# A change to a kernel

A Trainium2 kernel in raw Bass. Each change is traced through the code before it is run; then its result is given, and at the end why.

## The inputs

The reference program's inputs, by name, type and shape:

~~~text
x: float32 [12500, 128]
src: int32 [412500]
dst: int32 [412500]
edge_attr_32: float32 [412500, 32]
edge_weight: float32 [412500]
L0_gnn_w_in: float32 [128, 64]
L0_gnn_b_in: float32 [64]
L0_gnn_w_f1: float32 [32, 64]
L0_gnn_b_f1: float32 [64]
L0_gnn_w_f2: float32 [64, 64]
L0_gnn_b_f2: float32 [64]
L0_gnn_w_o1: float32 [64, 128]
L0_gnn_b_o1: float32 [128]
L0_gnn_w_o2: float32 [128, 128]
L0_gnn_b_o2: float32 [128]
L1_gnn_W: float32 [128, 128]
L1_gnn_b: float32 [128]
L1_gnn_gamma: float32 [128]
L1_gnn_beta: float32 [128]
~~~

## The kernel

This version passes the check below. Parts that the changes do not touch are left out, as marked.

~~~python
from contextlib import ExitStack
import concourse.bass as bass
from concourse import mybir
F32 = mybir.dt.float32
BF16 = mybir.dt.bfloat16
I32 = mybir.dt.int32
U32 = mybir.dt.uint32
F16 = mybir.dt.float16
ALU = mybir.AluOpType
ACT = mybir.ActivationFunctionType
AX = mybir.AxisListType
P = 128
N, E = 12500, 412500
D, F, R = 128, 64, 32
J = 8
# ... lines 16 to 48 left out
NBK = HI
BT = 36
# ... lines 51 to 56 left out
SEG = (13, 8)
# ... lines 58 to 64 left out
HA, HB = 13, 8
HG = 32
# ... lines 67 to 70 left out
def free(g):
    return g + 1
# ... lines 73 to 109 left out
class Memory:
    def __init__(self, nc, ctx):
# ... lines 112 to 138 left out
        self.ps = ctx.enter_context(nc.psum_tensor("ps", [P, 8, 512], F32))
# ... lines 140 to 144 left out
        self.hi16 = self.big[:, 22128:23792].bitcast(BF16)
        self.hb16 = self.big[:, 23792:25456].bitcast(BF16)
        self.work = self.big[:, 16128:16128 + WORK]
# ... lines 148 to 169 left out
        self.iota_w = view(P, P)
# ... lines 171 to 195 left out
def zero_table(eng, table, width, zeros, done):
    flat = table.rearrange("(p r) d -> p (r d)", p=P)
    per = NT * width // P // 3
    for t in range(3):
        n = per // ZERO_COLS
        eng.dma_start(flat[:, t * per:(t + 1) * per].rearrange("p (n c) -> p n c", n=n),
                      zeros[:, :].unsqueeze(1).to_broadcast([P, n, ZERO_COLS])).then_inc(done, 16)
# ... lines 203 to 210 left out
def setup_stages(nc, m, io):
    ps, work = m.ps, m.work
# ... lines 213 to 232 left out
    hot = m.arena[:, 8192:8192 + (HA + HB) * HG * J // 2].bitcast(BF16)
    hot_a = hot[:, 0:HA * HG * J].rearrange("p (g a j) -> p g a j", a=HA, j=J)
    hot_b = hot[:, HA * HG * J:].rearrange("p (g b j) -> p g b j", b=HB, j=J)
# ... lines 236 to 268 left out
    with ExitStack() as ctx:
# ... lines 270 to 318 left out
        def _(act):
# ... lines 320 to 329 left out
            act.dma_start(m.bin_s.rearrange("o (t d) -> o t d", t=B),
                          io["b_in"].rearrange("(o i d) -> o i d", o=1, i=1).to_broadcast([1, B, F])).then_inc(s_w, 16)
            act.dma_start(b2_f, io["b_f2"].rearrange("(o d) -> o d", o=1).to_broadcast([3, F])).then_inc(s_b2in, 16)
            act.dma_start(m.bo1_s[:, :], io["b_o1"].rearrange("(p o) -> p o", o=1)).then_inc(s_w, 16)
            act.dma_start(m.bo2_s[:, :], io["b_o2"].rearrange("(o d) -> o d", o=1).to_broadcast([NP, D])).then_inc(s_w, 16)
# ... lines 335 to 342 left out
            def stage(before, here, after):
                if here and not (isinstance(here[0], int) and here[0] + 2 >= NB):
# ... lines 345 to 377 left out
        def _(pool):
# ... lines 379 to 385 left out
            nc.gpsimd.iota(m.iota_w[:, :], [[1, P]], base=0, channel_multiplier=0,
# ... lines 387 to 415 left out
        def _(pe):
# ... lines 417 to 433 left out
            for c in range(GC):
                t = pe.matmul(psM[:, c * P:(c + 1) * P], lim[:, c:c + 1].to_broadcast([P, P]), m.ident[:, :],
# ... lines 436 to 445 left out
            def count_digits(k):
                pe.wait_ge(s_hot, ready(k, 0))
                for g in range(HG):
                    mm = pe.matmul(psB, hot[:, HA * J * g:HA * J * (g + 1)], hot[:, HA * HG * J + HB * J * g:HA * HG * J + HB * J * (g + 1)], start=False, stop=False,
# ... lines 450 to 481 left out
        def _(dve):
# ... lines 483 to 510 left out
            nc.vector.tensor_reduce(tile_min, v, AX.X, ALU.min).then_inc(s_tile, 1)
            nc.vector.tensor_reduce(tile_max, v, AX.X, ALU.max).then_inc(s_tile, 1)
            nc.vector.tensor_copy(mid, fg["dst"].rearrange("p (n e) -> p n e", e=CHUNK)[:, :, CHUNK // 2]).then_inc(s_tile, 1)
            dve.wait_ge(s_tile, 3)
            nc.vector.tensor_reduce(lim[:, 0:GC], tile_min.rearrange("p (c t) -> p c t", c=GC), AX.X, ALU.min).then_inc(s_lim, 1)
            nc.vector.tensor_reduce(lim[:, GC:2 * GC], tile_max.rearrange("p (c t) -> p c t", c=GC), AX.X,
                                    ALU.max).then_inc(s_lim, 1)
            for edge, off in zip((tile_min, tile_max), tile_off):
                nc.vector.tensor_tensor(off.rearrange("p (k t) -> p k t", t=TILES), edge.rearrange("p (k t) -> p k t", t=TILES),
                                        mid.unsqueeze(2).to_broadcast([P, 8, TILES]), ALU.subtract).then_inc(s_tile, 1)
# ... lines 521 to 523 left out
            for t, (w, n) in enumerate(FIRST):
                nc.vector.tensor_scalar(strays[:, 0, t, :], tile_off[0].rearrange("p (k t) -> p t k", t=TILES)[:, t, :],
                                        float(w), float(NT), ALU.is_lt, ALU.mult)
                last = nc.vector.tensor_scalar(strays[:, 1, t, :], tile_off[1].rearrange("p (k t) -> p t k", t=TILES)[:, t, :],
                                               float(w + n - 1), float(NT), ALU.is_gt, ALU.mult)
# ... lines 529 to 534 left out
            nc.vector.tensor_reduce(widest, spans, AX.X, ALU.max).then_inc(s_lim, 1)
# ... lines 536 to 543 left out
            nc.vector.tensor_copy(m.hi16, hi_int).then_inc(s_dig, 1)
# ... lines 545 to 553 left out
            nc.vector.tensor_scalar(m.stat, m.hi16, float(BROWS), None, ALU.mult).then_inc(s_dig, 1)
            dve.wait_ge(s_own, 5)
            nc.vector.tensor_scalar(own, m.iota_w[:, 0:J], pid[:, 1:2], None, ALU.is_equal)
            nc.vector.tensor_scalar(fold_up, m.iota_w[:, 0:HA], pid[:, 2:3], None, ALU.is_equal).then_inc(s_own, 1)
            nc.vector.tensor_scalar(pid[:, 3:4], pid[:, 2:3], 1.0, None, ALU.subtract).then_inc(s_own, 1)
            dve.wait_ge(s_own, 7)
            nc.vector.scalar_tensor_tensor(fold, m.iota_w[:, 0:HA], pid[:, 3:4], fold_up, ALU.is_equal,
                                           ALU.subtract).then_inc(s_fold, 1)
            nc.vector.tensor_scalar(inner, pid[0:HA, 0:1], float(HA - 1), None, ALU.is_lt)
            nc.vector.tensor_scalar(extra, pid[0:HA, 0:1], float(HA - 1), float(HPADS), ALU.is_ge, ALU.mult).then_inc(s_fold, 1)
            dve.wait_ge(s_dig, 6)
            def count_buckets(t):
                nc.vector.tensor_tensor(diag, psB.rearrange("p (b j) -> p b j", b=HB),
                                        own[0:HA * J, :].unsqueeze(1).to_broadcast([HA * J, HB, J]), ALU.mult).then_inc(s_count, 1)
                dve.wait_ge(s_count, 2 * t + 1)
                nc.vector.tensor_reduce(per_b[:, HB * t:HB * t + HB], diag, AX.X, ALU.add).then_inc(s_count, 1)
            def digit_hots(k):
# ... lines 571 to 577 left out
                for a in range(HA):
                    nc.vector.tensor_scalar(hot_a[:, :, a, :], m.hi16[:, cols].rearrange("p (g j) -> p g j", j=J), float(HB * a), None, ALU.is_ge)
# ... lines 580 to 582 left out
            hi_of = m.hi16.rearrange("p (g j) -> p g j", j=J)
            rank_of = m.stat.rearrange("p (g j) -> p g j", j=J)
            half = GPAD // 2
            def mark_twins(n):
                d, part = n % (J - 1) + 1, slice(half * (n // (J - 1)), half * (n // (J - 1)) + half)
                same = twins[:, 0:half * (J - d)].rearrange("p (g j) -> p g j", g=half)
                dve.wait_ge(s_twin, 2 * n)
                nc.vector.tensor_tensor(same, hi_of[:, part, d:J], hi_of[:, part, 0:J - d], ALU.is_equal).then_inc(s_twin, 1)
                dve.wait_ge(s_twin, 2 * n + 1)
                nc.vector.tensor_tensor(rank_of[:, part, d:J], rank_of[:, part, d:J], same, ALU.add).then_inc(s_twin, 1)
# ... lines 593 to 616 left out
            nc.vector.tensor_scalar(b2_row, b2_high, m.ident[0:3, 0:1], None, ALU.mult).then_inc(s_b2, 1)
# ... lines 618 to 621 left out
            nc.vector.scalar_tensor_tensor(b2_row, b2_mid, m.ident[0:3, 1:2], b2_row, ALU.mult, ALU.add).then_inc(s_b2, 1)
            dve.wait_ge(s_b2, 6)
            for j in range(J):
                nc.vector.scalar_tensor_tensor(m.b2_s[:, F * j:F * j + F], b2_low, m.ident[0:3, 2:3], b2_row,
                                               ALU.mult, ALU.add).then_inc(s_b2, 1)
# ... lines 627 to 632 left out
            lead = start[:, :, 0].unsqueeze(2).to_broadcast([1, NBT, GB])
# ... lines 634 to 638 left out
            nc.vector.tensor_scalar(bounds[:, 0:DENSE], bounds[:, 0:DENSE], 0.0, float(NT), ALU.is_lt, ALU.mult).then_inc(s_bound, 1)
            dve.wait_ge(s_bound, 3)
            nc.vector.tensor_reduce(limits[:, 0:1], bounds, AX.X, ALU.max)
            nc.vector.tensor_reduce(limits[:, 1:2], psS[0:1, 0:P], AX.X, ALU.max).then_inc(s_bound, 1)
# ... lines 643 to 646 left out
            nc.vector.tensor_scalar(cnt, psN, -1.0, None, ALU.mult).then_inc(s_broken, 1)
# ... lines 648 to 656 left out
            nc.vector.tensor_scalar(short, short, inner, None, ALU.mult).then_inc(s_broken, 1)
            dve.wait_ge(s_broken, 8)
            nc.vector.tensor_reduce(worst, broken, AX.X, ALU.max).then_inc(s_broken, 1)
            dve.wait_ge(s_folded, 2)
            nc.vector.tensor_scalar(limits[:, 2:3], psV, float(NT), None, ALU.mult).then_inc(s_bound, 1)
            dve.wait_ge(s_bound, 5)
            dve.wait_ge(s_split, 2 * NB + 2)
            nc.vector.tensor_scalar(m.negwin[:, :], m.base_bc[:, :], work[:, 5950:5951], -1.0, ALU.add, ALU.mult).then_inc(s_bc, 1)
            nc.vector.tensor_reduce(flag_f, limits, AX.X, ALU.max).then_inc(s_fl, 1)
# ... lines 666 to 670 left out
        for t in range(3):
            body(3 * i + t, t, i)
    for b in range(NBK - NBK % 3, NBK):
        body(b, b % 3, b // 3)
def bucket_rows(b):
    return BT if isinstance(b, int) and b == NBK - 1 else REST
def slot_of(part, here):
    return (here[1] - SEG_FROM[part[0]]) % 2
def staged_parts(eng, n, stage):
    def near(g):
        return [(k, k % 2, k // 2) if 0 <= k < n else None for k in (g - 1, g, g + 1)]
    def part(g):
        for phase, at in enumerate(SEG_FROM):
            if at <= g <= at + NBK - 1:
                return phase, g - at
        return None
    def loop(a, z):
        with eng.Fori(0, (z - a) // 2) as i:
            for c in (a, a + 1):
                at = part(a)
                stage(*[(2 * i + k, k % 2, i + k // 2) for k in (c - 1, c, c + 1)],
                      (at[0], 2 * i + c - SEG_FROM[at[0]]) if at else None)
    def alone(g):
        stage(*near(g), part(g))
    alone(-1)
    alone(0)
    loop(1, SEG_FROM[0])
    alone(SEG_FROM[0])
    loop(SEG_FROM[0] + 1, SEG_FROM[0] + NBK - 1)
    alone(SEG_FROM[0] + NBK - 1)
    alone(SEG_FROM[1])
    loop(SEG_FROM[1] + 1, SEG_FROM[1] + NBK - 1)
    alone(SEG_FROM[1] + NBK - 1)
    loop(SEG_FROM[1] + NBK, n - 2)
    for g in (n - 2, n - 1, n):
        alone(g)
def filter_layer(nc, m, io):
    sems = filter_stages(nc, m, io)
    nc.clear_and_free_semaphores(sems)
    nc.all_engine_barrier()
def filter_stages(nc, m, io):
    ps, work = m.ps, m.work
    def slots(at, width, n=2):
        return [work[:, at + width * s:at + width * s + width] for s in range(n)]
    attr = slots(0, J * R)
    weight = slots(512, J)
    hwin = [v.bitcast(BF16) for v in slots(528, 3 * F // 2)]
    drow = [v[0:2, :].bitcast(BF16) for v in slots(720, GE // 2)]
    attrT = work[:, 1744:2000]
    log1p = work[:, 2000:2512]
    relu = work[:, 2512:3024]
    hid = slots(3024, 512)
    pick = [v.bitcast(BF16) for v in slots(4048, J * P // 2)]
    weighed = work[:, 5072:5584]
    hot = work[:, 5584:5584 + NBK * J // 2].bitcast(BF16).rearrange("p (h j) -> p h j", j=J)
    msg = work[:, 7664:8176]
# ... lines 727 to 734 stand in the diff
    count = slots(11576, 1)
    degrow = m.arena[0:1, :]
    seg = [m.xs_wide[:, SEG[0] * MROW // 2 * t:SEG[0] * MROW // 2 * (t + 1)].bitcast(BF16).rearrange("p (r c) -> p r c", c=MROW)
           for t in range(2)]
    seg_hot = m.xs_wide[:, 2522:2522 + P * SEG[0] // 2].bitcast(BF16)
    seg_low = m.xs_wide[:, 3354:3362].bitcast(BF16)
    seg_small = m.xs_wide[:, 3362:3362 + F]
    seg_agg = [m.xs_wide[:, 3426 + F * t:3426 + F * t + F] for t in range(2)]
    node_early = m.xs_wide[:, 3554:3554 + P * BT // 2].bitcast(BF16).rearrange("p (n r) -> p n r", r=BT)
    bucket = [m.arena[:, BT * MROW // 2 * t:BT * MROW // 2 * (t + 1)].bitcast(BF16).rearrange("p (r c) -> p r c", c=MROW)
              for t in range(3)]
    node_hot = [v.bitcast(BF16) for v in slots(0, P * BT // 2, 3)]
    node_of = work[:, 6912:9216].bitcast(BF16).rearrange("p (n r) -> p n r", r=BT)
    low_bits = [v.bitcast(BF16) for v in slots(9216, BT // 2, 3)]
    sums = slots(9280, 3 * F, 3)
    small = slots(9856, F, 3)
    agg = slots(10048, F, 3)
    before_rest = slots(10240, 2 * F, 3)
    first_parts = slots(10624, F, 3)
    e_attr, e_weight = attr, weight
    e_srow = [v[0:2, :].bitcast(BF16) for v in slots(544, GE // 2)]
    e_attrT = work[:, 2832:3088]
    e_log1p = work[:, 3088:3600]
    e_relu = work[:, 3600:4112]
    e_hid = slots(4112, 512)
    gidx = [v.bitcast(U32) for v in slots(11788, J)]
    grow = slots(5136, J * F)
    one_lo = work[:, 6160:6672].bitcast(BF16)
    one_hi = work[:, 6672:6672 + 396].bitcast(BF16)
    same = [v.bitcast(BF16) for v in slots(7136, J * P // 2)]
    e_weighed = work[:, 8160:8672]
    e_msg = work[:, 8672:9184]
    parts = [v.bitcast(BF16) for v in slots(9184, 3 * J * F // 2)]
    summed = slots(10720, J * F)
    e_sidx = [v.bitcast(U32) for v in slots(11744, J)]
    earlier = slots(11760, J)
    first = work[:, 11776:11776 + J]
    dst_i = work[:, 2592:2592 + J].bitcast(I32)
    lo_i = work[:, 2600:2600 + J].bitcast(I32)
    hi_i = work[:, 2608:2608 + J].bitcast(I32)
    lo_f = work[:, 2616:2616 + J]
    hi_f = work[:, 2624:2624 + J]
    NHI = NT // P
    deg_hl = work[0:NHI, 8160:8160 + P]
    tabs = work[0:NP, 0:K * B * F].rearrange("p (k n) -> p k n", k=K)
    half_sum = [work[0:NP, 1024 + 256 * t:1280 + 256 * t] for t in range(3)]
    ps_deg = ps[0:1, 0, 0:P]
    ps_seg = ps[:, 0, P:P + 3 * F]
    ps_hid = ps[:, 1, :]
    ps_filt = ps[:, 2, :]
# ... lines 785 to 790 stand in the diff
    e_ps_sum = ps[:, 4, :]
    e_ps_src = ps[:, 5:7, :].rearrange("p a b -> p (a b)")
    e_ps_dst = ps[:, 7, :]
    sems = []
    with ExitStack() as ctx:
        def sem(name):
            sems.append(nc.alloc_semaphore(name="filter_" + name))
            return sems[-1]
        edges_in = [sem("edges_loaded0"), sem("edges_loaded1")]
        window_in = [sem("window_loaded0"), sem("window_loaded1")]
        gathered = [sem("rows_gathered0"), sem("rows_gathered1")]
        scattered = m.scattered
        attr_turned, attr_copied, hid_made, ln_made, hid_done = (
            sem("attr_turned"), sem("attr_copied"), sem("hid_made"), sem("ln_made"), sem("hid_done"))
        act_steps, window_turn = sem("act_steps"), sem("window_turn")
        src_out, dst_out, same_done, far_done, pick_done = (
            sem("src_broadcast"), sem("dst_broadcast"), sem("same_done"), sem("far_done"), sem("pick_done"))
        filt_made, row_picked, weighed_done, msg_done = (
            sem("filter_made"), sem("rows_picked"), sem("weighed_done"), sem("msg_done"))
        high_done, rest_done, mid_done, low_done = sem("high_done"), sem("rest_done"), sem("mid_done"), sem("low_done")
        sum_made, sum_copied, first_done, idx_done = (
            sem("sum_made"), sem("sum_copied"), sem("first_done"), sem("idx_done"))
        hot_done, prefix_made, rank_mul, rank_done, total_made = (
            sem("rank_hots"), sem("prefix_made"), sem("rank_products"), sem("rank_done"), sem("total_made"))
        hots_added, holes_put, deg_zeroed = sem("rank_hots_added"), sem("holes_put"), sem("deg_zeroed")
        deg_turned, deg_added, gidx_done, pool_turn = (
            sem("deg_turned"), sem("deg_added"), sem("gidx_done"), sem("pool_turn"))
        digits, onehots, deg_counted, deg_stored = (
            sem("dst_digits"), sem("onehots_done"), sem("deg_counted"), sem("deg_stored"))
        deg_final, tables_put, srcT_done = sem("deg_final"), sem("tables_put"), sem("srcT_done")
        bucket_in = [sem(f"bucket_loaded{t}") for t in range(3)]
        parts_in, parts_out = [sem(f"parts_loaded{t}") for t in range(3)], [sem("parts_stored0"), sem("parts_stored1")]
        seg_in = [sem("segment_loaded0"), sem("segment_loaded1")]
        seg_seen = sem("segment_seen")
        seg_lows, seg_hots, seg_summed, seg_halves, seg_folded = (
            sem("segment_lows"), sem("segment_hots"), sem("segment_summed"), sem("segment_halves"), sem("segment_folded"))
        x_back, parts_added = sem("x_loaded_again"), sem("parts_added")
        agg_out = [sem(f"agg_stored{t}") for t in range(3)]
        low_put, nodes_hot, bucket_summed, sums_out, halves, agg_done = (
            sem("low_bits"), sem("node_hots"), sem("bucket_summed"), sem("sums_copied"), sem("agg_halves"), sem("agg_done"))
        tabs_in, added_up, agg_put = sem("tables_in"), sem("tables_summed"), sem("agg_put")
        block = ctx.enter_context(nc.Block())
        def load_attr(sp, g, s, last):
            at = E - GE if last else g * GE
            sp.dma_start(attr[s], io["edge_attr"][bass.ds(at, GE), :].rearrange("(p j) r -> p (j r)", p=P)).then_inc(edges_in[s], 16)
        def load_weight(sp, g, s, last):
            at = E - GE if last else g * GE
            sp.dma_start(weight[s], io["edge_weight"][bass.ds(at, GE)].rearrange("(p j) -> p j", p=P)).then_inc(window_in[s], 16)
        def sync_windows(sp):
            def load_edges(g, s, last=False):
                load_attr(sp, g, s, last)
                sp.dma_start(drow[s], m.dst_hl[bass.ds(g, 1), :, :].rearrange("o t e -> (o t) e")).then_inc(edges_in[s], 16)
            def load_window(g, s, last=False):
                load_weight(sp, g, s, last)
                base = sp.value_load(m.base_i[0:1, bass.ds(g, 1)], min_val=0, max_val=N)
                sp.dma_start(hwin[s], m.h_parts[bass.ds(base, P), :]).then_inc(window_in[s], 16)
            def turn(k, s):
# ... lines 848 to 858 left out
            sp.dma_start(degrow.rearrange("o (n c) -> o n c", c=ZERO_COLS),
                         m.zeros[0:1, :].unsqueeze(1).to_broadcast([1, NT // ZERO_COLS, ZERO_COLS])).then_inc(deg_zeroed, 16)
# ... lines 861 to 865 left out
            def load_seg(phase, k, s):
                q = (NBK - 1) * phase + k
                if phase == 1 and isinstance(k, int) and k == 0:
                    sp.wait_ge(seg_summed, NBK)
                if not isinstance(k, int) or k >= 2:
# ... lines 871 to 923 left out
            def load_bucket(b, t):
                if isinstance(b, int) and b == NBK - 1:
# ... lines 926 to 936 left out
            def turn(b, t, i):
                if not isinstance(b, int):
# ... lines 939 to 942 left out
                if not isinstance(b, int):
# ... lines 944 to 1007 left out
        def pe_windows(pe):
# ... lines 1009 to 1022 left out
                pe.wait_ge(ln_made, free(g))
                for q in range(4):
                    mm = pe.matmul(ps_hid[:, P * q:P * q + P], m.w1_s[:, q % 2, :], attrT[:, P * (q // 2):P * (q // 2) + P],
                                   start=True, stop=True)
                mm.then_inc(hid_made, 1)
            def rows(g, s, turn):
                pe.wait_ge(window_in[s], 32 * (turn + 1))
                pe.wait_ge(pick_done, ready(g, 0))
                pe.wait_ge(msg_done, free(g))
                for j in range(J):
                    for n in range(3):
                        mm = pe.matmul(ps_row[:, F * j:F * j + F], pick[s][:, P * j:P * j + P], hwin[s][:, F * n:F * n + F],
                                       start=(n == 0), stop=(n == 2))
                mm.then_inc(row_picked, 1)
            def filters(g, s):
                pe.wait_ge(hid_done, ready(g, 1))
                pe.wait_ge(weighed_done, free(g))
                pe.matmul(ps_filt, m.ones3[:, :], m.b2_s[:, :], start=True, stop=False, skip_group_check=True)
                for q in range(J // 2):
                    mm = pe.matmul(ps_filt[:, P * q:P * q + P], hid[s][:, P * q:P * q + P], m.w2_s[:, :],
                                   start=False, stop=(q == J // 2 - 1), skip_group_check=True)
                mm.then_inc(filt_made, 1)
            def prefix(g):
                pe.wait_ge(hots_added, ready(g, 0))
                pe.matmul(ps_rank, lower, tile_hot, start=False, stop=False, skip_group_check=True).then_inc(prefix_made, 1)
            def degrees(g, s):
                pe.wait_ge(deg_added, free(g))
                pe.matmul(ps_deg, count[s], m.ident[:, :], start=True, stop=True).then_inc(deg_turned, 1)
            def totals(g):
                pe.wait_ge(rank_mul, ready(g, 0))
                pe.matmul(ps_rank, m.below[:, :], tile_hot, start=False, stop=False, skip_group_check=True).then_inc(total_made, 1)
            def sum_seg(phase, k, s):
                q = (NBK - 1) * phase + k
                n = SEG[phase]
                pe.wait_ge(seg_hots, q + 2)
                pe.wait_ge(seg_folded, q + 1)
                hots = seg_hot[:, 0:P * n].rearrange("p (n r) -> p n r", r=n)
                for r in range(n):
                    mm = pe.matmul(ps_seg, hots[:, :, r], seg[s][:, r, 0:3 * F], start=(r == 0), stop=(r == n - 1))
                mm.then_inc(seg_summed, 1)
            def stage(before, here, after, part):
                if part and not (isinstance(part[1], int) and part[1] == 0):
                    sum_seg(part[0], part[1] - 1, slot_of(part, here) ^ 1)
                if after:
                    turn_attr(*after)
                    spread_dst(*after[:2])
                    hidden(after[0])
                if here:
                    prefix(here[0])
                    rows(*here)
                    filters(*here[:2])
                    degrees(*here[:2])
                    totals(here[0])
            pe.sem_inc(row_picked, 2)
            pe.sem_inc(filt_made, 2)
            pe.sem_inc(hid_made, 1)
            pe.sem_inc(total_made, 1)
            pe.sem_inc(deg_turned, 2)
            pe.sem_inc(bucket_summed, 3)
            pe.matmul(ps_rank, m.zeros[0:1, 0:P], m.zeros[0:1, 0:NBK], start=True, stop=False, skip_group_check=True)
            pe.wait_ge(tables_put, 4)
            pe.sem_inc(seg_summed, 1)
            staged_parts(pe, G, stage)
            def add_bucket(b, t, i):
                pe.wait_ge(nodes_hot, b + 4)
                pe.wait_ge(sums_out, b + 1)
                n = bucket_rows(b)
                hots = node_hot[t][:, 0:P * n].rearrange("p (n r) -> p n r", r=n)
                for r in range(n):
                    mm = pe.matmul(ps_bucket[t], hots[:, :, r], bucket[t][:, r, 0:3 * F], start=(r == 0), stop=(r == n - 1))
                mm.then_inc(bucket_summed, 1)
            thirds(pe, add_bucket)
        def pe_general(pe):
            def hidden(g, s, turn):
                pe.wait_ge(edges_in[s], 32 * (turn + 1))
                pe.wait_ge(ln_made, free(g))
                for q in range(2):
                    t = pe.transpose(e_ps_attr[:, P * q:P * q + P], e_attr[s][:, P * q:P * q + P], m.ident[:, :])
                t.then_inc(attr_turned, 1)
                pe.wait_ge(attr_copied, ready(g, 1))
                for q in range(4):
                    mm = pe.matmul(ps_hid[:, P * q:P * q + P], m.w1_s[:, q % 2, :], e_attrT[:, P * (q // 2):P * (q // 2) + P],
                                   start=True, stop=True)
                mm.then_inc(hid_made, 1)
            def spread_src(g, s):
                pe.wait_ge(same_done, free(g))
                for q in range(2):
                    mm = pe.matmul(e_ps_src[:, 512 * q:512 * q + 512], m.split[:, :], e_srow[s][:, 512 * q:512 * q + 512],
                                   start=True, stop=True)
                mm.then_inc(src_out, 1)
            def filters(g, s):
                pe.wait_ge(hid_done, ready(g, 1))
                pe.wait_ge(weighed_done, free(g))
                pe.matmul(ps_filt, m.ones3[:, :], m.b2_s[:, :], start=True, stop=False, skip_group_check=True)
                for q in range(J // 2):
                    mm = pe.matmul(ps_filt[:, P * q:P * q + P], e_hid[s][:, P * q:P * q + P], m.w2_s[:, :],
                                   start=False, stop=(q == J // 2 - 1), skip_group_check=True)
                mm.then_inc(filt_made, 1)
            def degrees(g, s, turn):
                pe.wait_ge(window_in[s], 16 * (turn + 1))
                pe.wait_ge(onehots, ready(g, 0))
                for j in range(J):
                    mm = pe.matmul(e_ps_dst[0:NHI, 0:P], one_hi.rearrange("p (j h) -> p j h", j=J)[:, j, :],
                                   one_lo[:, P * j:P * j + P], start=False, stop=False, skip_group_check=True)
                mm.then_inc(deg_counted, 1)
            def add_rows(g, s):
                pe.wait_ge(same_done, ready(g, 1))
                pe.wait_ge(low_done, ready(g, 1))
                pe.wait_ge(sum_copied, free(g))
                for j in range(J):
                    for n in range(3):
                        at = J * F * n + F * j
                        mm = pe.matmul(e_ps_sum[:, F * j:F * j + F], same[s][:, P * j:P * j + P], parts[s][:, at:at + F],
                                       start=(n == 0), stop=(n == 2))
                mm.then_inc(sum_made, 1)
            def stage(before, here, after):
                if after:
                    hidden(*after)
                if here:
                    degrees(*here)
# ... lines 1143 to 1173 left out
        def act_windows(act):
# ... lines 1175 to 1208 left out
            act.wait_ge(tables_put, 6)
            for a, z in ((0, WIDE), (WIDE, NP)):
                act.dma_start(m.xs_flat[a:z, 0:X_USED], io["x"].rearrange("(p c) d -> p (c d)", p=NP)[a:z, 0:X_USED]).then_inc(x_back, 16)
            def copy_sums(b, t, i):
                act.wait_ge(bucket_summed, b + 4)
                act.wait_ge(agg_done, b + 1)
                nc.scalar.copy(sums[t], ps_bucket[t]).then_inc(sums_out, 1)
            thirds(act, copy_sums)
            act.wait_ge(x_back, 32)
        def act_general(act):
            act.sem_inc(attr_copied, 1)
            act.sem_inc(ln_made, 1)
            act.sem_inc(sum_copied, 1)
            def stage(before, here, after):
                if after:
                    g = after[0]
                    act.wait_ge(attr_turned, ready(g, 0))
                    act.wait_ge(hid_made, free(g))
                    nc.scalar.copy(e_attrT, e_ps_attr).then_inc(attr_copied, 1)
                if before:
                    g, s, _ = before
                    act.wait_ge(msg_done, ready(g, 1))
                    act.wait_ge(sum_made, free(g))
                    nc.scalar.copy(parts[s][:, 0:J * F], e_msg).then_inc(high_done, 1)
                if after:
                    act_log1p(act, after[0], e_log1p, e_relu, 0)
                if before:
                    g, s, _ = before
                    act.wait_ge(rest_done, ready(g, 0))
                    nc.scalar.copy(parts[s][:, J * F:2 * J * F], e_msg).then_inc(mid_done, 1)
                if after:
                    act_log1p(act, after[0], e_log1p, e_relu, 1)
                if before:
                    g, s, _ = before
                    act.wait_ge(sum_made, ready(g, 2))
                    for k in range(K):
                        act.wait_ge(m.agg_added[k], 32 * g + ZEROED - 32)
                    nc.scalar.copy(summed[s], e_ps_sum).then_inc(sum_copied, 1)
            for k in range(K):
                act.wait_ge(m.agg_added[k], ZEROED)
            staged(act, G, stage)
        @block.scalar
        def _(act):
            act.preload_act_table_set("natural_log_exp_and_others")
            flag = act.value_load(m.flag_i[0:1, 0:1], min_val=0, max_val=1)
            with act.If(flag == 1):
                act_windows(act)
            with act.Else():
                act_general(act)
            act.wait_ge(attr_copied, G)
        def dve_hidden(dve, g, hid, relu, log1p):
            dve.wait_ge(ln_made, ready(g, 1))
            dve.wait_ge(filt_made, free(g))
            nc.vector.tensor_tensor(hid, relu, log1p, ALU.add).then_inc(hid_done, 1)
        def dve_weigh(dve, g, s, weighed):
            dve.wait_ge(filt_made, ready(g, 2))
            nc.vector.tensor_tensor(weighed.rearrange("p (j f) -> p j f", j=J), ps_filt.rearrange("p (j f) -> p j f", j=J),
# ... lines 1266 to 1272 stand in the diff
            dve.sem_inc(nodes_hot, 3)
            dve.sem_inc(deg_added, 1)
            dve.wait_ge(tables_put, 4)
            dve.wait_ge(deg_zeroed, 16)
            def message(g, s):
                dve_weigh(dve, g, s, weighed)
# ... lines 1279 to 1295 stand in the diff
                                        row[s][:, :, 0:F], ALU.subtract).then_inc(rest_done, 1)
            def low(g, s):
                nc.vector.scalar_tensor_tensor(row[s][:, :, 3 * F], m.hi16[:, bass.ds(g * J, J)], -float(P),
                                               m.srcF[:, bass.ds(g * J, J)], ALU.mult, ALU.add)
                dve.wait_ge(mid_done, ready(g, 0))
                nc.vector.tensor_tensor(row[s][:, :, 2 * F:3 * F], msg.rearrange("p (j f) -> p j f", j=J), row[s][:, :, F:2 * F],
                                        ALU.subtract).then_inc(low_done, 1)
            def places(g, s):
                dve.wait_ge(rank_done, ready(g, 0))
                nc.vector.tensor_tensor(sidx[s], rank[s], m.stat[:, bass.ds(g * J, J)], ALU.add).then_inc(idx_done, 1)
            def degrees(g):
                base = dve.value_load(m.base_i[0:1, bass.ds(g, 1)], min_val=0, max_val=N)
                dve.wait_ge(deg_turned, ready(g, 2))
                here = degrow[:, bass.ds(base, P)]
                nc.vector.tensor_tensor(here, here, ps_deg, ALU.add).then_inc(deg_added, 1)
                dve.wait_ge(deg_added, ready(g, 1))
            def fold_seg(phase, k, s):
                q = (NBK - 1) * phase + k
                dve.wait_ge(seg_summed, q + 2)
                dve.sem_inc(seg_seen, 1)
                nc.vector.tensor_copy(seg_small, ps_seg[:, 2 * F:3 * F]).then_inc(seg_halves, 1)
                dve.wait_ge(seg_halves, 2 * q + 1)
                nc.vector.tensor_tensor(seg_small, seg_small, ps_seg[:, F:2 * F], ALU.add).then_inc(seg_halves, 1)
                dve.wait_ge(seg_halves, 2 * q + 2)
                dve.wait_ge(parts_out[s], part_stores(phase, s, k))
                nc.vector.tensor_tensor(seg_agg[s], seg_small, ps_seg[:, 0:F], ALU.add).then_inc(seg_folded, 1)
            def hot_seg(phase, k, s):
                q = (NBK - 1) * phase + k
                n = SEG[phase]
                dve.wait_ge(seg_in[s], seg_loads(phase, s, k))
                dve.wait_ge(seg_hots, q + 1)
# ... lines 1327 to 1333 stand in the diff
            def part_stores(phase, s, k):
                return 16 * (((NBK - s) // 2) * phase + 1) + 8 * (k - s)
            def stage(before, here, after, part):
# ... lines 1337 to 1343 stand in the diff
                    degrees(before[0])
                    rest(*before[:2])
                if here:
                    ranks(*here[:2])
                if before:
                    low(*before[:2])
# ... lines 1350 to 1357 stand in the diff
            dve.sem_inc(seg_hots, 1)
            nc.vector.tensor_copy(node_early, m.iota_w[:, :].unsqueeze(2).to_broadcast([P, P, BT])).then_inc(tables_put, 1)
            dve.wait_ge(tables_put, 5)
            staged_parts(dve, G, stage)
            dve.sem_inc(deg_final, 1)
            dve.wait_ge(total_made, free(G))
            dve.wait_ge(bucket_in[0], 16)
            nc.vector.tensor_copy(node_of, node_early).then_inc(tables_put, 1)
            dve.wait_ge(tables_put, 6)
            def hot_nodes(b, t, i):
                dve.wait_ge(bucket_in[t], 16 * i + 16)
                dve.wait_ge(nodes_hot, b + 1)
                n = bucket_rows(b)
                nc.vector.tensor_copy(low_bits[t][:, 0:n], bucket[t][:, 0:n, 3 * F]).then_inc(low_put, 1)
                dve.wait_ge(low_put, b + 1)
                dve.wait_ge(bucket_summed, b + 1)
                nc.vector.tensor_tensor(node_hot[t][:, 0:P * n].rearrange("p (n r) -> p n r", r=n), node_of[:, :, 0:n],
                                        low_bits[t][:, 0:n].unsqueeze(1).to_broadcast([P, P, n]), ALU.is_equal).then_inc(nodes_hot, 1)
            thirds(dve, hot_nodes)
        def dve_general(dve):
            nc.vector.tensor_scalar(m.srcT[:, :], m.srcF[:, :], m.trash[:, 0:1], None, ALU.subtract).then_inc(srcT_done, 1)
            dve.wait_ge(srcT_done, 1)
            dve.sem_inc(same_done, 1)
            def hots(g, s):
                nc.vector.tensor_copy(dst_i, m.dstF[:, bass.ds(g * J, J)]).then_inc(digits, 1)
                dve.wait_ge(digits, 5 * g + 1)
                nc.vector.tensor_scalar(hi_i, dst_i, 7, None, ALU.logical_shift_right).then_inc(digits, 1)
                nc.vector.tensor_scalar(lo_i, dst_i, P - 1, None, ALU.bitwise_and).then_inc(digits, 1)
                dve.wait_ge(digits, 5 * g + 3)
                nc.vector.tensor_copy(hi_f, hi_i).then_inc(digits, 1)
                nc.vector.tensor_copy(lo_f, lo_i).then_inc(digits, 1)
                dve.wait_ge(digits, 5 * g + 5)
                dve.wait_ge(deg_counted, free(g))
                for one, width, at in ((one_lo, P, lo_f), (one_hi, NHI, hi_f)):
                    last = nc.vector.tensor_tensor(one.rearrange("p (j h) -> p j h", j=J),
                                                   m.iota_w[:, 0:width].unsqueeze(1).to_broadcast([P, J, width]),
                                                   at.unsqueeze(2).to_broadcast([P, J, width]), ALU.is_equal)
                last.then_inc(onehots, 1)
            def indices(g, s):
                if not isinstance(g, int):
                    dve.wait_ge(msg_done, g)
                nc.vector.tensor_copy(gidx[s], m.dstF[:, bass.ds(g * J, J)]).then_inc(gidx_done, 1)
            def matches(g, s, turn, tiles):
                if 0 in tiles:
                    dve.wait_ge(src_out, ready(g, 0))
                    dve.wait_ge(sum_made, free(g))
                for j in tiles:
                    mm = nc.vector.scalar_tensor_tensor(same[s][:, P * j:P * j + P], e_ps_src.rearrange("p (j e) -> p j e", j=J)[:, j, :],
                                                        m.srcF[:, bass.ds(g * J + j, 1)], m.below[:, :], ALU.is_equal, ALU.mult,
                                                        accum_out=earlier[s][:, j:j + 1])
                if J - 1 in tiles:
                    mm.then_inc(same_done, 1)
            def places(g, s):
                dve.wait_ge(same_done, ready(g, 1))
                nc.vector.scalar_tensor_tensor(first, earlier[s], 1.0, m.srcT[:, bass.ds(g * J, J)], ALU.is_equal,
                                               ALU.mult).then_inc(first_done, 1)
# ... lines 1414 to 1417 left out
            def message(g, s, turn):
# ... lines 1419 to 1421 left out
                nc.vector.tensor_tensor(e_msg, grow[s], e_weighed, ALU.mult).then_inc(msg_done, 1)
# ... lines 1423 to 1501 left out
        def pool_general(pool):
            for k in range(K):
                zero_table(pool, m.agg_tab[k], F, m.zeros, m.agg_added[k])
            def gather(g, s, turn):
                pool.wait_ge(gidx_done, ready(g, 0))
                if not isinstance(g, int):
# ... lines 1508 to 1579 left out
def norm_rows(nc, dve, m, norm, q, s, out):
    dve.wait_ge(norm.rooted, 2 * q + 2)
    for t in range(B):
        last = nc.vector.tensor_scalar(out[:, D * t:D * t + D], xs_row(m, q, t), norm.pair[s][:, t, 0:1],
                                       norm.rstd[s][:, t:t + 1], ALU.subtract, ALU.mult)
    last.then_inc(norm.normed, 1)
def norm_shift(nc, dve, norm, q, s):
    dve.wait_ge(norm.rooted, 2 * q + 2)
    nc.vector.scalar_tensor_tensor(norm.shift[s], norm.pair[s][:, :, 0], -1.0, norm.rstd[s], ALU.mult,
                                   ALU.mult).then_inc(norm.shifted, 1)
# ... lines 1590 to 1595 left out
def node_update(nc, m, io):
    ps, work = m.ps, m.work
# ... lines 1598 to 1612 left out
    with ExitStack() as ctx:
# ... lines 1614 to 1630 left out
        def _(sp):
# ... lines 1632 to 1648 left out
            def stage(at):
                if at[3] and not (isinstance(at[3][0], int) and at[3][0] < 2):
# ... lines 1651 to 1664 left out
        def _(pool):
            pool.sem_inc(y_low, 1)
            def add_bias(g):
                rows_here = m.xs[:, bass.ds(g * B, B), :]
                nc.gpsimd.tensor_tensor(rows_here, rows_here, m.bo2_s[:, :].unsqueeze(1).to_broadcast([NP, B, D]),
# ... lines 1670 to 1746 left out
        def _(act):
# ... lines 1748 to 1759 left out
            def copy_agg(g):
                act.wait_ge(agg_turned, ready(g, 2))
                if not isinstance(g, int) or g:
                    act.wait_ge(hid_made, g)
                nc.scalar.copy(aggT, ps_a).then_inc(agg_copied, 1)
            def copy_x(g):
                act.wait_ge(x_turned, ready(g, 2))
                if not isinstance(g, int) or g:
# ... lines 1768 to 1855 left out
def graph_layer(nc, m, io):
    ps, work = m.ps, m.work
# ... lines 1858 to 1865 left out
    earlier = slots(7270, J)
# ... lines 1867 to 1879 left out
    with ExitStack() as ctx:
# ... lines 1881 to 2027 left out
        def dense_hots(dve):
# ... lines 2029 to 2081 left out
            for t in range(4):
                wide = min(P, 448 - P * t)
                nc.vector.tensor_scalar(m.iota_half[:, P * t:P * t + wide], m.iota_w[:, 0:wide], float(P * t), None,
# ... lines 2085 to 2087 left out
            nc.vector.tensor_tensor(mine, mine, m.base_bc[:, DENSE:G].unsqueeze(2).to_broadcast([P, NPG, J]),
                                    ALU.subtract).then_inc(placed, 1)
            nc.vector.tensor_scalar(m.six, m.trash[0:CB, 0:1], float(TRASH), -float(SLOTS), ALU.subtract,
                                    ALU.mult).then_inc(sel_done, 1)
            dve.wait_ge(sel_done, 1)
            nc.vector.tensor_scalar(m.sel_t, m.iota_w[0:CB, :], m.six, None, ALU.add).then_inc(sel_done, 1)
# ... lines 2094 to 2096 left out
            nc.vector.scalar_tensor_tensor(m.sel, m.sel_t, float(SLOTS - 1), m.sel, ALU.is_le, ALU.mult).then_inc(sel_done, 1)
# ... lines 2098 to 2114 left out
            nc.vector.tensor_scalar(code, hi, float(HALF), float(SHIFT), ALU.is_ge, ALU.mult).then_inc(digits, 1)
            nc.vector.tensor_tensor(d4, d4, m.mid.unsqueeze(2).to_broadcast([P, 4, CHUNK]), ALU.subtract).then_inc(digits, 1)
# ... lines 2117 to 2119 left out
            nc.vector.scalar_tensor_tensor(code, dst, float(HALF), code, ALU.mult, ALU.add).then_inc(digits, 1)
# ... lines 2121 to 2267 left out
        def same_rows(dve, g, s):
            dve.wait_ge(dst_out, ready(g, 0))
            dve.wait_ge(sum_made, free(g))
            for j in range(J):
                mm = nc.vector.scalar_tensor_tensor(same[s][:, P * j:P * j + P], ps_dst.rearrange("p (j e) -> p j e", j=J)[:, j, :],
                                                    m.dstF[:, bass.ds(g * J + j, 1)], m.below[:, :], ALU.is_equal, ALU.mult,
# ... lines 2274 to 2278 left out
            nc.vector.scalar_tensor_tensor(first, earlier[s], 1.0, dstT, ALU.is_equal, ALU.mult).then_inc(first_done, 1)
# ... lines 2280 to 2287 left out
        def _(dve):
# ... lines 2289 to 2293 left out
            with dve.Else():
# ... lines 2295 to 2301 left out
                with dve.Fori(0, NB) as q:
                    dve.wait_ge(tabs_in, q * (16 * K) + 16 * K)
                    nc.vector.tensor_reduce(total, tabs.rearrange("p (k n) -> p n k", k=K), AX.X, ALU.add).then_inc(tot_done, 1)
# ... lines 2305 to 2308 left out
def norm_and_store(nc, m, io):
    ps, work = m.ps, m.work
# ... lines 2311 to 2320 left out
    with ExitStack() as ctx:
# ... lines 2322 to 2385 left out
        def _(dve):
            dve.sem_inc(scaled, 2)
            def scale_sums(q, s, turn):
                here = m.arena[:, bass.ds(q * BW, BW)]
                dve.wait_ge(spread, ready(q, 2))
                nc.vector.tensor_tensor(here, here, ps_d[s], ALU.mult).then_inc(scaled, 1)
# ... lines 2392 to 2405 left out
            nc.vector.tensor_tensor(scale, std, m.gbb[:, 1:2], ALU.mult).then_inc(bn_ready, 1)
            dve.wait_ge(bn_agg, 4)
            dve.wait_ge(bn_ready, 2)
            nc.vector.tensor_tensor(mean_scale, mean_b, scale, ALU.mult).then_inc(bn_ready, 1)
# ... lines 2410 to 2450 left out
~~~

## The check

Each version is built for the chip and then run in the instruction-level simulator with its race detector on. The run must end, and the outputs must be finite and agree with the reference within bounds. A version can fail by a data race, a semaphore race, a deadlock, NaN or inf, wrong values, a read of memory that it has not written, or a refusal by the build. The simulator fills memory that was never written with NaN and refuses most reads of bytes that still belong to an earlier tile.

## Change 1, to the kernel above

~~~diff
--- before.py
+++ after.py
@@ -727,8 +727,7 @@
     row = [v.bitcast(BF16).rearrange("p (j c) -> p j c", j=J) for v in slots(8176, J * MROW // 2)]
     far = work[:, 9728:10240].bitcast(BF16)
     tile_hot = m.spare[:, 0:NBK]
-    prod = work[:, 10240:10240 + NBK * J].rearrange("p (h j) -> p h j", j=J)
-    digit = work[:, 11024:11024 + NBK * J // 2].bitcast(BF16).rearrange("p (h j) -> p h j", j=J)
+    prod = work[:, 10240:10240 + NBK * J].rearrange("p (j h) -> p j h", j=J)
     lower = work[:, 11416:11544]
     sidx = [v.bitcast(U32) for v in slots(11544, J)]
     rank = slots(11560, J)
@@ -785,6 +784,7 @@
     ps_row = ps[:, 3, :]
     ps_rank = ps[:, 4, 0:NBK]
     ps_attr = ps[:, 5, 0:2 * P]
+    ps_count = ps[:, 4, P:2 * P]
     ps_dst = ps[:, 6:8, :].rearrange("p a b -> p (a b)")
     ps_bucket = [ps[:, t, 0:3 * F] for t in range(3)]
     e_ps_attr = ps[:, 1, 0:2 * P]
@@ -1266,7 +1266,7 @@
                                     weight[s].unsqueeze(2).to_broadcast([P, J, F]), ALU.mult).then_inc(weighed_done, 1)
             dve.wait_ge(weighed_done, ready(g, 1))
         def dve_windows(dve):
-            nc.vector.tensor_copy(digit, m.iota_w[:, 0:NBK].unsqueeze(2).to_broadcast([P, NBK, J])).then_inc(tables_put, 1)
+            nc.vector.tensor_copy(ps_count, m.iota_w[:, :]).then_inc(tables_put, 1)
             nc.vector.tensor_scalar(lower, m.below[:, :], -1.0, 1.0, ALU.mult, ALU.add).then_inc(tables_put, 1)
             for s in range(2):
                 nc.vector.memset(row[s][:, :, MROW - 1:MROW], 0.0).then_inc(tables_put, 1)
@@ -1279,17 +1279,19 @@
                 dve.wait_ge(row_picked, ready(g, 2))
                 dve.wait_ge(low_done, free(g))
                 nc.vector.tensor_tensor(msg, ps_row, weighed, ALU.mult).then_inc(msg_done, 1)
-            def rank_hots(g):
-                nc.vector.tensor_tensor(hot, digit, m.hi16[:, bass.ds(g * J, J)].unsqueeze(1).to_broadcast([P, NBK, J]),
+            def rank_hots(g, part):
+                dve.wait_ge(total_made, free(g))
+                nc.vector.tensor_tensor(hot, ps_count[:, 0:NBK].unsqueeze(2).to_broadcast([P, NBK, J]), m.hi16[:, bass.ds(g * J, J)].unsqueeze(1).to_broadcast([P, NBK, J]),
                                         ALU.is_equal).then_inc(hot_done, 1)
+                if part and not (isinstance(part[1], int) and part[1] == NBK - 1):
+                    hot_seg(*part)
                 dve.wait_ge(hot_done, ready(g, 0))
-                dve.wait_ge(total_made, free(g))
                 nc.vector.tensor_reduce(tile_hot, hot, AX.X, ALU.add).then_inc(hots_added, 1)
             def ranks(g, s):
                 dve.wait_ge(prefix_made, ready(g, 0))
-                nc.vector.tensor_tensor(prod, hot, ps_rank.unsqueeze(2).to_broadcast([P, NBK, J]), ALU.mult).then_inc(rank_mul, 1)
+                nc.vector.tensor_tensor(prod.rearrange("p j h -> p h j"), hot, ps_rank.unsqueeze(2).to_broadcast([P, NBK, J]), ALU.mult).then_inc(rank_mul, 1)
                 dve.wait_ge(rank_mul, ready(g, 0))
-                nc.vector.tensor_reduce(rank[s], prod.rearrange("p h j -> p j h"), AX.X, ALU.add).then_inc(rank_done, 1)
+                nc.vector.tensor_reduce(rank[s], prod, AX.X, ALU.add).then_inc(rank_done, 1)
             def rest(g, s):
                 dve.wait_ge(high_done, ready(g, 0))
                 nc.vector.tensor_tensor(msg.rearrange("p (j f) -> p j f", j=J), msg.rearrange("p (j f) -> p j f", j=J),
@@ -1327,7 +1329,8 @@
                 nc.vector.tensor_copy(seg_low[:, 0:n], seg[s][:, 0:n, 3 * F]).then_inc(seg_lows, 1)
                 dve.wait_ge(seg_lows, q + 1)
                 dve.wait_ge(seg_summed, q + 1)
-                nc.vector.tensor_tensor(seg_hot[:, 0:P * n].rearrange("p (n r) -> p n r", r=n), node_early[:, :, 0:n],
+                nc.vector.tensor_tensor(seg_hot[:, 0:P * n].rearrange("p (n r) -> p n r", r=n),
+                                        ps_count.unsqueeze(2).to_broadcast([P, P, n]),
                                         seg_low[:, 0:n].unsqueeze(1).to_broadcast([P, P, n]), ALU.is_equal).then_inc(seg_hots, 1)
             def seg_loads(phase, s, k):
                 return 16 * (((NBK - s) // 2) * phase + 1) + 8 * (k - s)
@@ -1337,7 +1340,7 @@
                 if before:
                     message(*before[:2])
                 if here:
-                    rank_hots(here[0])
+                    rank_hots(here[0], (*part, slot_of(part, here)) if part else None)
                 if part and not (isinstance(part[1], int) and part[1] == 0):
                     fold_seg(part[0], part[1] - 1, slot_of(part, here) ^ 1)
                 if before:
@@ -1350,8 +1353,6 @@
                     places(*before[:2])
                 if after:
                     dve_hidden(dve, after[0], hid[after[1]], relu, log1p)
-                if part and not (isinstance(part[1], int) and part[1] == NBK - 1):
-                    hot_seg(part[0], part[1], slot_of(part, here))
             for t in range(2):
                 dve.sem_inc(parts_out[t], 16)
             dve.sem_inc(seg_folded, 1)
~~~

### Trace

1. Hunks in order.
- Hunk 1: `prod` keeps its words from 10240 but is viewed `p j h`; the SBUF table `digit` is removed.
- Hunk 2: new `ps_count = ps[:, 4, P:2 * P]`, PSUM bank 4, fp32 columns 128 to 255. `ps_rank = ps[:, 4, 0:NBK]` is in the same bank.
- Hunk 3: the first DVE instruction of `dve_windows` writes `ps_count` from `m.iota_w` instead of `digit`; it still increments `tables_put`.
- Hunk 4: `rank_hots` gains `part`, waits on `total_made` first, reads `ps_count[:, 0:NBK]`, and calls `hot_seg` between the compare and the reduce. `ranks` writes `prod` through a `p h j` view and reduces it directly.
- Hunk 5: `hot_seg` reads `ps_count` in place of `node_early`.
- Hunk 6: the new call of `rank_hots`.
- Hunk 7: the `hot_seg` call at the end of `stage` is removed.

2. Sizes and operands. The old `digit` ran from 11024 to `lower` at 11416: 392 words = NBK·8/2, and `prod` has 784 = NBK·8 words, so NBK ≤ 98. `ps_rank` (columns 0 to 97 at most) and `ps_count` (128 to 255) are disjoint. The copy writes fp32 into PSUM, a 4-byte dtype. Each new `tensor_tensor` has one PSUM input; the other (`m.hi16`, `seg_low`) is in SBUF. In `ranks` the product still lands at (h, j) through the view, and `AX.X` on `p j h` sums over h, giving [P, J] as before.

3. Every user of bank 4 on the windows path. PE: the opening `pe.matmul(ps_rank, m.zeros[0:1, 0:P], m.zeros[0:1, 0:NBK], start=True, ...)`, then `prefix` and `totals` per group. DVE before the change: only `ranks`. DVE after: also the copy into `ps_count` and the two compares. All span 128 partitions, so all four quadrants. The Trainium skill, "PSUM — Partial Sum Buffer", states that two engines on one bank and quadrant at once collide even on disjoint columns, a TensorE write against a VectorE write included, and that guarding goes by bank, not by address. Each new DVE access therefore needs an order against each PE write to `ps_rank`.

4. The opening pair. PE prologue:
`pe.sem_inc(bucket_summed, 3)`, then the zeroing matmul into `ps_rank`, then `pe.wait_ge(tables_put, 4)`.
The matmul stands before the wait and carries no `then_inc`. DVE prologue: `nc.vector.tensor_copy(ps_count, m.iota_w[:, :]).then_inc(tables_put, 1)` is the first line of `dve_windows`, with no wait in front of it. Does anything put one before the other? Copy before matmul would need PE to wait on `tables_put` ≥ 1 ahead of the matmul; the printed wait comes after. Matmul before copy would need DVE to wait on a PE increment; all the `sem_inc` lines but `pe.sem_inc(seg_summed, 1)` precede the matmul and DVE waits on none of them there. Lines 1009 to 1022 lie among the helper definitions of `pe_windows` and are left out, as are the engine entry functions of PE and DVE. On the printed lines a PE write and a DVE write go to bank 4, same quadrants, at the start of both streams, with no semaphore between them. Before the change this DVE instruction wrote SBUF, so the pair is new. This is an unordered bank conflict that does not depend on the data.

5. Does the matmul spoil the table? `start=True` clears the written-bits of the bank, not its data, and no matmul addresses columns 128 to 255. If the copy lands, `ps_count` holds 0 to 127 per partition. Its first read comes after `dve.wait_ge(tables_put, 4)`, reached by the copy, `lower` and two memsets: 1+1+2 = 4. The read-after-write is closed by that wait.

6. `rank_hots` compare in the loop. `free(g)` = g+1 and PE pre-increments `total_made` by 1. For g=0 the wait is ≥ 1, met by `pe.sem_inc(total_made, 1)`, which is issued before the zeroing matmul. So the first read of `ps_count` has no order from this wait against that matmul. An indirect order exists only if DVE has by then waited on a later matmul: `dve_hidden(dve, 0, ...)` in stage −1 waits on `ln_made`, which follows `hidden(0)` through ACT code that is left out. For g=1 the wait is ≥ 2, met by `totals(0)`; for g=50 it is ≥ 51, met by `totals(49)`; the last group likewise. The next PE write, `prefix(g)`, waits on `hots_added`, raised by the reduce that follows `dve.wait_ge(hot_done, ready(g, 0))`. The compare sits between `totals(g-1)` and `prefix(g)`, closed on both sides for g ≥ 1.

7. `hot_seg` compare. It now follows the `total_made` wait, so `totals(g-1)` is complete. Is it complete before `prefix(g)`? It increments `seg_hots`; DVE then waits only on `hot_done`, which the earlier compare raises, and issues the reduce that raises `hots_added`. PE waits on `seg_hots` ≥ q+2 only in `sum_seg` of the next stage, after `prefix(g)`. The order rests on the reduce completing after the `seg_hot` compare. The PSUM page gives the VectorE queue as strict FIFO, while the Trainium skill, "VectorE: DVE Perf Modes", warns that consecutive instructions overlap at the tail without a semaphore. No wait on `seg_hots` stands between them; the order goes through `hots_added` of the later reduce, first met at stage `SEG_FROM[0]`.

8. Can the earlier `hot_seg` deadlock? It waits `seg_summed` ≥ q+1. With the pre-increment of 1, q=0 passes at once; q=1 needs `sum_seg` of q=0, run at the head of the same PE stage. That needs `seg_hots` ≥ 2 (pre-increment plus `hot_seg` q=0, previous DVE stage) and `seg_folded` ≥ 1 (pre-increment). For q=40: `sum_seg(39)` needs `seg_hots` ≥ 41 from `hot_seg(39)` and `seg_folded` ≥ 40 from `fold_seg(38)`, both one DVE stage back. `hot_seg(k)` now precedes `fold_seg(k-1)`, which raises `seg_seen`. `seg_in[s]` for k comes from `load_seg`, whose wait under `k >= 2` is left out. In printed terms slot s is freed by `sum_seg(k-2)`, seen in `fold_seg(k-2)` one stage earlier. No cycle appears in the printed lines.

9. The removed block takes the four waits of `hot_seg` with it, and they reappear in `rank_hots` under the same guard on `NBK - 1`. `here` is set whenever `part` is, since `slot_of(part, here)` already reads `here[1]`. `seg_low` and `seg_hot` are overwritten after the waits on `seg_hots` ≥ q+1 and `seg_summed` ≥ q+1, unchanged. `node_early` is still written and counted: `tables_put` reaches 5, then 6.

10. Weighing. The operands are legal, the arithmetic is unchanged, and no deadlock follows from the printed lines. The first fault is the pair in step 4: the DVE copy into `ps_count` and the PE zeroing matmul into `ps_rank`, both in bank 4, with no semaphore edge on any schedule, met at the start of the windows branch if `flag == 1` selects it. Behind it ranks the g=0 read in step 6, possible only. The forecast is a PSUM bank conflict reported as a data race.

Verdict before the run: it fails with a data race (chance of passing: 30 in 100).

### Result

The version failed with a data race.

~~~text
PsumBankConflict: PSUM bank conflict (core 0): PE WRITE(ps) and the earlier DVE WRITE(ps) both use PSUM bank 4, partitions 0-31, and nothing orders them: the earlier instruction is DVE instruction #440 and engine PE is only synchronized with DVE instructions through #439.
Prior Instruction I-4148 : DVE TensorCopy out=[dt.float32@ps_set+2176:[[4096, 128], [1, 128]]] in=[dt.float32@big_set+31360:[[33084, 128], [1, 128]]]  update:S[filter_tables_put]++1
Current Instruction I-2322 :  PE Matmult out=[dt.float32@ps_set+2048:[[4096, 128], [1, 98]]] in=[dt.float32@big_set+28448:[[33084, 1], [1, 98]], dt.float32@big_set+28448:[[33084, 1], [1, 128]]] start_tensor_calc=True stop_tensor_calc=False tile_size=(32, 128) tile_position=(0, 0) 
~~~

## Trying a fix

Step 4 found this fault: I-4148, DVE #440, is the copy into `ps_count`, and PE's I-2322 is the zeroing matmul into `ps_rank`; PE knows DVE only through #439. A repair can supply one edge between them. Matmul before copy also closes step 6's read at g=0.

~~~diff
--- before.py
+++ after.py
@@ -1077,8 +1077,7 @@
             pe.sem_inc(filt_made, 2)
             pe.sem_inc(hid_made, 1)
-            pe.sem_inc(total_made, 1)
             pe.sem_inc(deg_turned, 2)
             pe.sem_inc(bucket_summed, 3)
-            pe.matmul(ps_rank, m.zeros[0:1, 0:P], m.zeros[0:1, 0:NBK], start=True, stop=False, skip_group_check=True)
+            pe.matmul(ps_rank, m.zeros[0:1, 0:P], m.zeros[0:1, 0:NBK], start=True, stop=False, skip_group_check=True).then_inc(total_made, 1)
             pe.wait_ge(tables_put, 4)
             pe.sem_inc(seg_summed, 1)
@@ -1267,4 +1266,5 @@
             dve.wait_ge(weighed_done, ready(g, 1))
         def dve_windows(dve):
+            dve.wait_ge(total_made, 1)
             nc.vector.tensor_copy(ps_count, m.iota_w[:, :]).then_inc(tables_put, 1)
             nc.vector.tensor_scalar(lower, m.below[:, :], -1.0, 1.0, ALU.mult, ALU.add).then_inc(tables_put, 1)
~~~

The matmul itself now supplies the first count of `total_made`, and the copy waits for it, so bank 4 changes hands in order. The total stays the same, and the matmul precedes PE's wait on `tables_put`, so no printed cycle arises. The next increment follows `hots_added`, hence the wait. What remains is left-out waits around the moved `hot_seg`. A pass is likely. Chance of passing: 83 in 100.

The patched version passed the check.

The run confirms that one edge from the zeroing matmul to the copy removes the reported pair; it was not run on a chip. The patch cures the fault and keeps the whole change. It gives up the freedom of the copy, and of the DVE prologue behind it, to run before that matmul. The `hot_seg` read of step 7 is untouched.

## Why change 1 failed

The rule comes from the Trainium skill, "PSUM — Partial Sum Buffer": two engines on one bank and quadrant at once collide even on disjoint columns. In the original kernel the matmul stood in the same place and was safe, because this DVE instruction wrote `digit` in SBUF.

A chip would be harmed when the two overlap: the page reports `PSUM_COLLISION` and mostly dropped VectorE writes. Not run on a chip.

The trace in hindsight. The forecast was right, and step 4 decided it by naming the pair that the message reports. The message fixes NBK at 98, inside the bound of step 2, and shows that the windows branch ran and that the left-out lines gave PE no order behind the copy. Steps 4, 6 and 8 rested partly on left-out lines. In the patched version the read doubted in step 6 follows the zeroing matmul, because the copy waits for it. The read of step 7 stands as it was; the simulator did not raise it, nor a deadlock from step 8.

To carry over. When a change moves a VectorE-written table from SBUF into free columns of a PSUM bank that matmuls already use, check every PE write to that bank, prologue matmuls included, for a semaphore order against the new write and reads.
